# Row sums and normalisation reworked: head rows summed on GpSimd and seeded into PSUM, the last two stream groups split into pieces, two-instruction division

A Trainium2 kernel in raw Bass, reviewed for correctness before it was run.

## The reference

~~~python
import numpy as np
import jax
import jax.numpy as jnp
def _softmax(x, axis=-1):
    return jax.nn.softmax(x, axis=axis)
def _gelu(x):
    return jax.nn.gelu(x, approximate=True)
def _silu(x):
    return jax.nn.silu(x)
def _sigmoid(x):
    return jax.nn.sigmoid(x)
def _layernorm(x, axis=-1, eps=1e-05):
    m = jnp.mean(x, axis=axis, keepdims=True)
    v = jnp.var(x, axis=axis, keepdims=True)
    return (x - m) / jnp.sqrt(v + eps)
def _scatter_add(tgt, idx, src, axis=0):
    return tgt.at[idx].add(src)
def _segment_sum(src, seg, n):
    return jax.ops.segment_sum(src, seg, n)
kernel_name = 'mk_rec_standalone_d1_rec_r8_d2d627'
def setup_inputs(seed: int=0):
    np.random.seed(seed)
    _w = jnp.asarray
    def _rec_inputs():
        import jax
        import jax.numpy as jnp
        _rk = jax.random.key(seed)
        r_decade_idxs = jax.random.randint(jax.random.fold_in(_rk, 1), (512, 12), 0, 2, jnp.int32)
        r_movie_idxs = jax.random.randint(jax.random.fold_in(_rk, 2), (512, 7500), 0, 2, jnp.int32)
        r_category_idxs = jax.random.randint(jax.random.fold_in(_rk, 3), (512, 32), 0, 2, jnp.int32)
        r_person_idxs = jax.random.randint(jax.random.fold_in(_rk, 4), (512, 12500), 0, 2, jnp.int32)
        r_company_idxs = jax.random.randint(jax.random.fold_in(_rk, 5), (512, 2500), 0, 2, jnp.int32)
        return (r_decade_idxs, r_movie_idxs, r_category_idxs, r_person_idxs, r_company_idxs)
    r_decade_idxs, r_movie_idxs, r_category_idxs, r_person_idxs, r_company_idxs = _rec_inputs()
    def _L0_rec_setup():
        import jax, jax.numpy as jnp
        import numpy as np
        B = 256
        LF = 64
        N_DEC, N_MOV, N_CAT, N_PER, N_COM = (12, 7500, 32, 12500, 2500)
        def _norm_rows(emb, s):
            mask = s != 0
            safe = jnp.where(mask, s, jnp.ones_like(s))
            return jnp.where(mask[:, None], emb / safe[:, None], emb)
        key = jax.random.key(seed)
        ks = jax.random.split(key, 10)
        def multihot(k, n):
            return jax.random.randint(k, (B, n), 0, 2, dtype=jnp.int32)
        def weight(k, n):
            return jax.random.normal(k, (n, LF), dtype=jnp.float32) * 0.02
        return {'decade_idxs': multihot(ks[0], N_DEC), 'movie_idxs': multihot(ks[1], N_MOV), 'category_idxs': multihot(ks[2], N_CAT), 'person_idxs': multihot(ks[3], N_PER), 'company_idxs': multihot(ks[4], N_COM), 'W_dec': weight(ks[5], N_DEC), 'W_mov': weight(ks[6], N_MOV), 'W_cat': weight(ks[7], N_CAT), 'W_per': weight(ks[8], N_PER), 'W_com': weight(ks[9], N_COM)}
    _L0_rec_all = _L0_rec_setup()
    _L0_rec_in = {k: v for k, v in _L0_rec_all.items() if k in ('W_dec', 'W_mov', 'W_cat', 'W_per', 'W_com')}
    del _L0_rec_all
    return {'r_decade_idxs': r_decade_idxs, 'r_movie_idxs': r_movie_idxs, 'r_category_idxs': r_category_idxs, 'r_person_idxs': r_person_idxs, 'r_company_idxs': r_company_idxs, 'L0_rec_W_dec': _L0_rec_in['W_dec'], 'L0_rec_W_mov': _L0_rec_in['W_mov'], 'L0_rec_W_cat': _L0_rec_in['W_cat'], 'L0_rec_W_per': _L0_rec_in['W_per'], 'L0_rec_W_com': _L0_rec_in['W_com']}
def reference(r_decade_idxs, r_movie_idxs, r_category_idxs, r_person_idxs, r_company_idxs, L0_rec_W_dec, L0_rec_W_mov, L0_rec_W_cat, L0_rec_W_per, L0_rec_W_com):
    import jax
    import jax.numpy as jnp
    def _L0_rec_ref(decade_idxs, movie_idxs, category_idxs, person_idxs, company_idxs, W_dec, W_mov, W_cat, W_per, W_com):
        import jax, jax.numpy as jnp
        import numpy as np
        B = 256
        LF = 64
        N_DEC, N_MOV, N_CAT, N_PER, N_COM = (12, 7500, 32, 12500, 2500)
        def _norm_rows(emb, s):
            mask = s != 0
            safe = jnp.where(mask, s, jnp.ones_like(s))
            return jnp.where(mask[:, None], emb / safe[:, None], emb)
        d = decade_idxs.astype(jnp.float32)
        m = movie_idxs.astype(jnp.float32)
        c = category_idxs.astype(jnp.float32)
        p = person_idxs.astype(jnp.float32)
        q = company_idxs.astype(jnp.float32)
        decades = d @ W_dec
        decades = _norm_rows(decades, jnp.sum(d, axis=1))
        movies = m @ W_mov
        decades = _norm_rows(decades, jnp.sum(m, axis=1))
        categories = _norm_rows(c @ W_cat, jnp.sum(c, axis=1))
        persons = _norm_rows(p @ W_per, jnp.sum(p, axis=1))
        companies = _norm_rows(q @ W_com, jnp.sum(q, axis=1))
        return jnp.concatenate([decades, movies, categories, persons, companies], axis=1)
    y = _L0_rec_ref(r_decade_idxs, r_movie_idxs, r_category_idxs, r_person_idxs, r_company_idxs, L0_rec_W_dec, L0_rec_W_mov, L0_rec_W_cat, L0_rec_W_per, L0_rec_W_com)
    return y
_drawn_inputs = setup_inputs
def setup_inputs(seed=0):
    import zlib
    import numpy as np
    out = dict(_drawn_inputs(seed))
    spreads = {}
    factors = {'L0_rec_W_dec': 200.0, 'L0_rec_W_cat': 8.0, 'L0_rec_W_per': 200.0, 'L0_rec_W_com': 64.0}
    for name, (base, spread) in spreads.items():
        noise = np.random.default_rng([zlib.crc32(name.encode()), seed]).standard_normal(out[name].shape)
        drawn = base * np.exp(spread * noise) if base else spread * noise
        out[name] = jnp.asarray(drawn.astype(out[name].dtype))
    for name, factor in factors.items():
        out[name] = (out[name] * factor).astype(out[name].dtype)
    return out
~~~

## The kernel before

This version passed the check below.

~~~python
from contextlib import ExitStack
import concourse.bass as bass
from concourse import mybir
F32 = mybir.dt.float32
I32 = mybir.dt.int32
ALU = mybir.AluOpType
P = 128
BATCH = 512
HALF = BATCH // 2
FACTORS = 64
GROUP = 4
SLOTS = 4
GX = GROUP * BATCH
GW = GROUP * FACTORS
STREAMED = {"person": 12500, "company": 2500, "movie": 7500}
SMALL = {"decade": 12, "category": 32}
OUT_ORDER = ["decade", "movie", "category", "person", "company"]
def split_rows(rows):
    chunks, rest = divmod(rows, P)
    return chunks // GROUP, chunks % GROUP, rest
PLAN = {name: split_rows(rows) for name, rows in STREAMED.items()}
N_GROUPS = sum(g for g, _, _ in PLAN.values())
HEAD_AT = {}
_at = 0
for _name, (_, _extra, _) in PLAN.items():
    HEAD_AT[_name] = _at
    _at += _extra
N_HEAD = _at
SHORT = {**{name: rest for name, (_, _, rest) in PLAN.items()}, **SMALL}
SHORT_AT = {name: i for i, name in enumerate(SHORT)}
def build(nc, x_stream, w_stream, x_head, w_head, x_short, w_short, out):
    PERSON_ROUNDS = PLAN["person"][0] // SLOTS
    COMPANY_ROUND = PERSON_ROUNDS
    MOVIE_ROUND = COMPANY_ROUND + 1
    ROUNDS, TAIL = divmod(N_GROUPS, SLOTS)
    assert PLAN["person"][0] % SLOTS == 0 and PLAN["company"][0] == SLOTS and TAIL == 2
    LAST = N_GROUPS - 1
    with ExitStack() as ctx:
        def sb(name, shape, dt=F32):
            return ctx.enter_context(nc.sbuf_tensor(name, shape, dt))
        def psum(name, columns):
            return ctx.enter_context(nc.psum_tensor(name, [P, 512], F32))[:, 0:columns]
        def sem(name):
            return ctx.enter_context(nc.semaphore(name))
        idx_ring = sb("idx_ring", [P, SLOTS, GX], I32)
        idxf_ring = sb("idxf_ring", [P, SLOTS, GX])
        w_ring = sb("w_ring", [P, SLOTS, GW])
        idx_head = sb("idx_head", [P, N_HEAD * BATCH], I32)
        idxf_head = sb("idxf_head", [P, N_HEAD * BATCH])
        w_head_sb = sb("w_head_sb", [P, N_HEAD * FACTORS])
        idx_short = sb("idx_short", [P, len(SHORT), BATCH], I32)
        idxf_short = sb("idxf_short", [P, len(SHORT), BATCH])
        w_short_sb = sb("w_short_sb", [P, len(SHORT), FACTORS])
        ones = sb("ones", [P, FACTORS])
        running = {name: sb(f"running_{name}", [P, GX]) for name in PLAN}
        is_zero = sb("is_zero", [P, 2 * HALF])
        safe = sb("safe", [P, 2 * HALF])
        inverse = sb("inverse", [P, 2 * HALF])
        small_out = sb("small_out", [P, 2 * HALF])
        result = {name: sb(f"result_{name}", [P, HALF]) for name in ("person", "company", "movie", "decade")}
        emb_ps = {name: psum(f"emb_ps_{name}", HALF) for name in PLAN}
        sum_ps = {name: psum(f"sum_ps_{name}", HALF) for name in PLAN}
        small_ps = psum("small_ps", 2 * HALF)
        small_sum_ps = psum("small_sum_ps", 2 * HALF)
        idx_loaded = [sem(f"idx_loaded_{s}") for s in range(SLOTS)]
        w_loaded = [sem(f"w_loaded_{s}") for s in range(SLOTS)]
        chunk_loaded = [sem(f"chunk_loaded_{c}") for c in range(GROUP)]
        idx_head_loaded = sem("idx_head_loaded")
        w_head_loaded = sem("w_head_loaded")
        idx_short_loaded = sem("idx_short_loaded")
        w_short_loaded = sem("w_short_loaded")
        ones_set = sem("ones_set")
        head_converted = sem("head_converted")
        converted = sem("converted")
        chunk_converted = sem("chunk_converted")
        summed = sem("summed")
        head_summed = sem("head_summed")
        products = sem("products")
        folded = sem("folded")
        tail_folded = sem("tail_folded")
        row_sums = sem("row_sums")
        movie_done = sem("movie_done")
        step = sem("step")
        finished = {name: sem(f"finished_{name}") for name in OUT_ORDER}
        stored = sem("stored")
        block = ctx.enter_context(nc.Block())
        def is_first(g):
            return isinstance(g, int) and g == 0
        @block.sync
        def _(sp):
            def load_w(g, s):
                sp.dma_start(w_ring[:, s, :], w_stream[bass.ds(g, 1)].rearrange("o p w -> (o p) w")
                             ).then_inc(w_loaded[s], 16)
            def load(g, s):
                load_w(g, s)
                sp.dma_start(idx_ring[:, s, :], x_stream[bass.ds(g, 1)].rearrange("o p x -> (o p) x")
                             ).then_inc(idx_loaded[s], 16)
            def wait_slot(g):
                sp.wait_ge(products, g + 1 - SLOTS)
                sp.wait_ge(summed, g + 1 - SLOTS)
            for s in range(SLOTS):
                load(s, s)
            sp.dma_start(w_head_sb[:], w_head).then_inc(w_head_loaded, 16)
            sp.dma_start(idx_head[:], x_head).then_inc(idx_head_loaded, 16)
            with sp.Fori(1, ROUNDS) as r:
                for s in range(SLOTS):
                    wait_slot(r * SLOTS + s)
                    load(r * SLOTS + s, s)
            wait_slot(LAST - 1)
            load(LAST - 1, 0)
            wait_slot(LAST)
            load_w(LAST, 1)
            for c in range(GROUP):
                chunk = slice(c * BATCH, (c + 1) * BATCH)
                sp.dma_start(idx_ring[:, 1, chunk], x_stream[LAST, :, chunk]).then_inc(chunk_loaded[c], 16)
            def store(name, tile):
                sp.wait_ge(finished[name], 1)
                sp.dma_start(out[OUT_ORDER.index(name)], tile).then_inc(stored, 16)
            store("category", small_out[:, HALF:2 * HALF])
            for name in ("person", "company", "decade"):
                store(name, result[name][:])
            sp.wait_ge(stored, 16 * len(OUT_ORDER))
        @block.gpsimd
        def _(pool):
            nc.gpsimd.memset(ones[:], 1.0).then_inc(ones_set, 1)
            steps = 0
            for n, (name, groups) in enumerate((("person", COMPANY_ROUND * SLOTS), ("company", MOVIE_ROUND * SLOTS))):
                pool.wait_ge(summed, groups)
                pool.wait_ge(head_summed, 2 * (n + 1))
                width = GX
                while width > BATCH:
                    width //= 2
                    r = running[name]
                    nc.gpsimd.tensor_tensor(r[:, 0:width], r[:, 0:width], r[:, width:2 * width],
                                            ALU.add).then_inc(folded, 1)
                    steps += 1
                    pool.wait_ge(folded, steps)
        @block.scalar
        def _(act):
            for name, rows in SHORT.items():
                i = SHORT_AT[name]
                act.dma_start(idx_short[0:rows, i, :], x_short[name]).then_inc(idx_short_loaded, 16)
                act.dma_start(w_short_sb[0:rows, i, :], w_short[name]).then_inc(w_short_loaded, 16)
            def convert(r, s):
                act.wait_ge(idx_loaded[s], 16 * r + 16)
                if isinstance(r, int) and r == 0:
                    pass
                else:
                    act.wait_ge(products, r * SLOTS + s + 1 - SLOTS)
                nc.scalar.copy(idxf_ring[:, s, :], idx_ring[:, s, :]).then_inc(converted, 1)
            for s in range(SLOTS):
                convert(0, s)
            act.wait_ge(idx_short_loaded, 16 * len(SHORT))
            for name, rows in SHORT.items():
                i = SHORT_AT[name]
                nc.scalar.copy(idxf_short[0:rows, i, :], idx_short[0:rows, i, :]).then_inc(head_converted, 1)
            act.wait_ge(idx_head_loaded, 16)
            nc.scalar.copy(idxf_head[:], idx_head[:]).then_inc(head_converted, 1)
            with act.Fori(1, ROUNDS) as r:
                for s in range(SLOTS):
                    convert(r, s)
            convert(ROUNDS, 0)
            act.wait_ge(products, LAST + 1 - SLOTS)
            for c in range(GROUP):
                chunk = slice(c * BATCH, (c + 1) * BATCH)
                act.wait_ge(chunk_loaded[c], 16)
                nc.scalar.copy(idxf_ring[:, 1, chunk], idx_ring[:, 1, chunk]).then_inc(chunk_converted, 1)
            act.wait_ge(movie_done, 1)
            nc.scalar.copy(result["movie"][:], emb_ps["movie"]).then_inc(finished["movie"], 1)
            act.wait_ge(finished["movie"], 1)
            act.dma_start(out[OUT_ORDER.index("movie")], result["movie"][:]).then_inc(stored, 16)
        @block.vector
        def _(dve):
            steps = [0]
            def then(ins):
                steps[0] += 1
                ins.then_inc(step, 1)
                dve.wait_ge(step, steps[0])
            def add_group(name, r, s, opens=False):
                g = r * SLOTS + s
                dve.wait_ge(idx_loaded[s], 16 * r + 16)
                sums = running[name][:]
                if opens:
                    nc.vector.tensor_copy(sums, idx_ring[:, s, :]).then_inc(summed, 1)
                else:
                    dve.wait_ge(summed, g)
                    nc.vector.tensor_tensor(sums, sums, idx_ring[:, s, :], ALU.add).then_inc(summed, 1)
            def add_head(name, n, groups):
                _, extra, rest = PLAN[name]
                dve.wait_ge(summed, groups)
                dve.wait_ge(idx_head_loaded, 16)
                sums = running[name][:, 0:extra * BATCH]
                a = HEAD_AT[name] * BATCH
                nc.vector.tensor_tensor(sums, sums, idx_head[:, a:a + extra * BATCH],
                                        ALU.add).then_inc(head_summed, 1)
                dve.wait_ge(idx_short_loaded, 16 * len(SHORT))
                sums = running[name][0:rest, extra * BATCH:(extra + 1) * BATCH]
                nc.vector.tensor_tensor(sums, sums, idx_short[0:rest, SHORT_AT[name], :],
                                        ALU.add).then_inc(head_summed, 1)
                dve.wait_ge(head_summed, 2 * (n + 1))
            def invert(sums, columns):
                then(nc.vector.tensor_scalar(is_zero[:, 0:columns], sums, 0.0, None, ALU.is_equal))
                then(nc.vector.tensor_tensor(safe[:, 0:columns], sums, is_zero[:, 0:columns], ALU.add))
                then(nc.vector.reciprocal(inverse[:, 0:columns], safe[:, 0:columns]))
            def finish(name, n):
                dve.wait_ge(row_sums, n + 1)
                invert(sum_ps[name], HALF)
                nc.vector.tensor_tensor(result[name][:], emb_ps[name], inverse[:, 0:HALF],
                                        ALU.mult).then_inc(finished[name], 1)
                dve.wait_ge(finished[name], 1)
            for s in range(SLOTS):
                add_group("person", 0, s, opens=(s == 0))
            add_head("person", 0, SLOTS)
            with dve.Fori(1, PERSON_ROUNDS) as r:
                for s in range(SLOTS):
                    add_group("person", r, s)
            for s in range(SLOTS):
                add_group("company", COMPANY_ROUND, s, opens=(s == 0))
            add_head("company", 1, MOVIE_ROUND * SLOTS)
            dve.wait_ge(row_sums, 1)
            invert(small_sum_ps, 2 * HALF)
            nc.vector.tensor_tensor(small_out[:], small_ps, inverse[:], ALU.mult).then_inc(finished["category"], 1)
            dve.wait_ge(finished["category"], 1)
            for s in range(SLOTS):
                add_group("movie", MOVIE_ROUND, s, opens=(s == 0))
            add_head("movie", 2, (MOVIE_ROUND + 1) * SLOTS)
            finish("person", 1)
            with dve.Fori(MOVIE_ROUND + 1, ROUNDS - 1) as r:
                for s in range(SLOTS):
                    add_group("movie", r, s)
            for s in range(SLOTS):
                add_group("movie", ROUNDS - 1, s)
                if s == 0:
                    finish("company", 2)
            add_group("movie", ROUNDS, 0)
            dve.wait_ge(summed, LAST)
            sums = running["movie"]
            width = GX
            n = 0
            while width > BATCH:
                width //= 2
                nc.vector.tensor_tensor(sums[:, 0:width], sums[:, 0:width], sums[:, width:2 * width],
                                        ALU.add).then_inc(tail_folded, 1)
                n += 1
                dve.wait_ge(tail_folded, n)
            dve.wait_ge(row_sums, 4)
            invert(sum_ps["movie"], HALF)
            nc.vector.tensor_tensor(result["decade"][:], small_out[:, 0:HALF], inverse[:, 0:HALF],
                                    ALU.mult).then_inc(finished["decade"], 1)
        @block.tensor
        def _(pe):
            def multiply(ps, weights, idx, start=False, stop=False):
                for h in range(2):
                    last = nc.tensor.matmul(ps[h * FACTORS:(h + 1) * FACTORS, :], weights,
                                            idx[:, h * HALF:(h + 1) * HALF], start=start, stop=stop)
                return last
            def multiply_group(name, r, s, opens=False):
                pe.wait_ge(w_loaded[s], 16 * r + 16)
                pe.wait_ge(converted, r * SLOTS + s + 1)
                for c in range(GROUP):
                    last = multiply(emb_ps[name], w_ring[:, s, c * FACTORS:(c + 1) * FACTORS],
                                    idxf_ring[:, s, c * BATCH:(c + 1) * BATCH], start=opens and c == 0)
                last.then_inc(products, 1)
            def multiply_head(name, stop):
                _, extra, rest = PLAN[name]
                for c in range(extra):
                    h = HEAD_AT[name] + c
                    multiply(emb_ps[name], w_head_sb[:, h * FACTORS:(h + 1) * FACTORS],
                             idxf_head[:, h * BATCH:(h + 1) * BATCH])
                i = SHORT_AT[name]
                multiply(emb_ps[name], w_short_sb[0:rest, i, :], idxf_short[0:rest, i, :], stop=stop)
            def sum_rows(name, n):
                pe.wait_ge(folded, 2 * (n + 1))
                multiply(sum_ps[name], ones[:], running[name][:, 0:BATCH], start=True,
                         stop=True).then_inc(row_sums, 1)
            for s in range(SLOTS):
                multiply_group("person", 0, s, opens=(s == 0))
            pe.wait_ge(w_short_loaded, 16 * len(SHORT))
            pe.wait_ge(head_converted, 1 + len(SHORT))
            pe.wait_ge(ones_set, 1)
            for n, (name, rows) in enumerate(SMALL.items()):
                i = SHORT_AT[name]
                columns = slice(n * HALF, (n + 1) * HALF)
                multiply(small_ps[:, columns], w_short_sb[0:rows, i, :], idxf_short[0:rows, i, :],
                         start=True, stop=True)
                last = multiply(small_sum_ps[:, columns], ones[0:rows, :], idxf_short[0:rows, i, :],
                                start=True, stop=True)
            last.then_inc(row_sums, 1)
            pe.wait_ge(w_head_loaded, 16)
            with pe.Fori(1, PERSON_ROUNDS) as r:
                for s in range(SLOTS):
                    multiply_group("person", r, s)
            multiply_head("person", stop=True)
            for s in range(SLOTS):
                multiply_group("company", COMPANY_ROUND, s, opens=(s == 0))
            multiply_head("company", stop=True)
            sum_rows("person", 0)
            for s in range(SLOTS):
                multiply_group("movie", MOVIE_ROUND, s, opens=(s == 0))
            multiply_head("movie", stop=False)
            sum_rows("company", 1)
            with pe.Fori(MOVIE_ROUND + 1, ROUNDS) as r:
                for s in range(SLOTS):
                    multiply_group("movie", r, s)
            multiply_group("movie", ROUNDS, 0)
            pe.wait_ge(w_loaded[1], 16 * (ROUNDS + 1))
            for c in range(GROUP):
                if c == 1:
                    pe.wait_ge(tail_folded, 2)
                    multiply(sum_ps["movie"], ones[:], running["movie"][:, 0:BATCH])
                pe.wait_ge(chunk_converted, c + 1)
                idx = idxf_ring[:, 1, c * BATCH:(c + 1) * BATCH]
                last_sum = multiply(sum_ps["movie"], ones[:], idx, start=(c == 0), stop=(c == GROUP - 1))
                last = multiply(emb_ps["movie"], w_ring[:, 1, c * FACTORS:(c + 1) * FACTORS], idx,
                                stop=(c == GROUP - 1))
                if c == GROUP - 1:
                    last_sum.then_inc(row_sums, 1)
                    last.then_inc(movie_done, 1)
def kernel(r_decade_idxs, r_movie_idxs, r_category_idxs, r_person_idxs, r_company_idxs,
           L0_rec_W_dec, L0_rec_W_mov, L0_rec_W_cat, L0_rec_W_per, L0_rec_W_com):
    import numpy as np
    import concourse.bacc as bacc
    from concourse.bass_utils import run_bass_kernel_spmd
    idx = {"person": r_person_idxs, "company": r_company_idxs, "movie": r_movie_idxs,
           "decade": r_decade_idxs, "category": r_category_idxs}
    wts = {"person": L0_rec_W_per, "company": L0_rec_W_com, "movie": L0_rec_W_mov,
           "decade": L0_rec_W_dec, "category": L0_rec_W_cat}
    arrays = {}
    def pieces(rows_by_col):
        stream, head, short = [], [], {}
        for name, (groups, extra, rest) in PLAN.items():
            a = np.asarray(rows_by_col[name])
            n = groups * GROUP * P
            stream.append(a[:n].reshape(groups, P, GROUP * a.shape[1]))
            head.append(a[n:n + extra * P].reshape(P, extra * a.shape[1]))
            short[name] = np.ascontiguousarray(a[n + extra * P:])
        for name in SMALL:
            short[name] = np.ascontiguousarray(rows_by_col[name])
        return np.concatenate(stream), np.concatenate(head, axis=1), short
    x_stream, x_head, x_short = pieces({k: np.asarray(v).T for k, v in idx.items()})
    w_stream, w_head, w_short = pieces(wts)
    nc = bacc.Bacc("TRN2", target_bir_lowering=False, num_devices=1)
    def given(name, a):
        arrays[name] = a
        return nc.dram_tensor(name, a.shape, mybir.dt.from_np(a.dtype), kind="ExternalInput").ap()
    args = [given("x_stream", x_stream), given("w_stream", w_stream),
            given("x_head", x_head), given("w_head", w_head),
            {k: given(f"x_short_{k}", v) for k, v in x_short.items()},
            {k: given(f"w_short_{k}", v) for k, v in w_short.items()}]
    out = nc.dram_tensor("out", (len(OUT_ORDER), P, HALF), F32, kind="ExternalOutput").ap()
    build(nc, *args, out)
    r = run_bass_kernel_spmd(nc, [arrays], core_ids=[0])
    blocks = r.results[0]["out"].reshape(len(OUT_ORDER), 2, FACTORS, HALF)
    return np.ascontiguousarray(blocks.transpose(1, 3, 0, 2).reshape(BATCH, len(OUT_ORDER) * FACTORS))
~~~

## The change

The change takes load off VectorE. GpSimd adds each streamed table's leftover chunks and short rows into a `head_sum` tile, and TensorE opens that table's row-sum accumulation with it. The last two stream groups are loaded, converted and multiplied in pieces, so the tail of the movie table pipelines more finely. The zero-safe division becomes a reciprocal followed by one fused `min` with 1.0 and a multiply, because a multihot row sum is either 0 or at least 1.

~~~diff
--- before.py
+++ after.py
@@ -25,8 +25,9 @@
 for _name, (_, _extra, _) in PLAN.items():
     HEAD_AT[_name] = _at
     _at += _extra
 N_HEAD = _at
+HEAD_ADDS = {name: sum(e + 1 for _, e, _ in list(PLAN.values())[:i + 1]) for i, name in enumerate(PLAN)}
 SHORT = {**{name: rest for name, (_, _, rest) in PLAN.items()}, **SMALL}
 SHORT_AT = {name: i for i, name in enumerate(SHORT)}
 def build(nc, x_stream, w_stream, x_head, w_head, x_short, w_short, out):
     PERSON_ROUNDS = PLAN["person"][0] // SLOTS
@@ -34,8 +35,10 @@
     MOVIE_ROUND = COMPANY_ROUND + 1
     ROUNDS, TAIL = divmod(N_GROUPS, SLOTS)
     assert PLAN["person"][0] % SLOTS == 0 and PLAN["company"][0] == SLOTS and TAIL == 2
     LAST = N_GROUPS - 1
+    TAIL_PIECES = [(0, slice(a, a + GX // 2)) for a in (0, GX // 2)]
+    LAST_PIECES = [(1, slice(c * BATCH, (c + 1) * BATCH)) for c in range(GROUP)]
     with ExitStack() as ctx:
         def sb(name, shape, dt=F32):
             return ctx.enter_context(nc.sbuf_tensor(name, shape, dt))
         def psum(name, columns):
@@ -52,10 +55,9 @@
         idxf_short = sb("idxf_short", [P, len(SHORT), BATCH])
         w_short_sb = sb("w_short_sb", [P, len(SHORT), FACTORS])
         ones = sb("ones", [P, FACTORS])
         running = {name: sb(f"running_{name}", [P, GX]) for name in PLAN}
-        is_zero = sb("is_zero", [P, 2 * HALF])
-        safe = sb("safe", [P, 2 * HALF])
+        head_sum = {name: sb(f"head_sum_{name}", [P, BATCH]) for name in PLAN}
         inverse = sb("inverse", [P, 2 * HALF])
         small_out = sb("small_out", [P, 2 * HALF])
         result = {name: sb(f"result_{name}", [P, HALF]) for name in ("person", "company", "movie", "decade")}
         emb_ps = {name: psum(f"emb_ps_{name}", HALF) for name in PLAN}
@@ -63,30 +65,31 @@
         small_ps = psum("small_ps", 2 * HALF)
         small_sum_ps = psum("small_sum_ps", 2 * HALF)
         idx_loaded = [sem(f"idx_loaded_{s}") for s in range(SLOTS)]
         w_loaded = [sem(f"w_loaded_{s}") for s in range(SLOTS)]
-        chunk_loaded = [sem(f"chunk_loaded_{c}") for c in range(GROUP)]
+        piece_loaded = [sem(f"piece_loaded_{i}") for i in range(len(TAIL_PIECES + LAST_PIECES))]
         idx_head_loaded = sem("idx_head_loaded")
         w_head_loaded = sem("w_head_loaded")
         idx_short_loaded = sem("idx_short_loaded")
         w_short_loaded = sem("w_short_loaded")
         ones_set = sem("ones_set")
         head_converted = sem("head_converted")
         converted = sem("converted")
-        chunk_converted = sem("chunk_converted")
+        piece_converted = sem("piece_converted")
         summed = sem("summed")
         head_summed = sem("head_summed")
+        piece_summed = sem("piece_summed")
         products = sem("products")
         folded = sem("folded")
         tail_folded = sem("tail_folded")
         row_sums = sem("row_sums")
         movie_done = sem("movie_done")
-        step = sem("step")
+        inverted = sem("inverted")
         finished = {name: sem(f"finished_{name}") for name in OUT_ORDER}
         stored = sem("stored")
         block = ctx.enter_context(nc.Block())
-        def is_first(g):
-            return isinstance(g, int) and g == 0
+        def is_first_round(r):
+            return isinstance(r, int) and r == 0
         @block.sync
         def _(sp):
             def load_w(g, s):
                 sp.dma_start(w_ring[:, s, :], w_stream[bass.ds(g, 1)].rearrange("o p w -> (o p) w")
@@ -99,21 +102,24 @@
                 sp.wait_ge(products, g + 1 - SLOTS)
                 sp.wait_ge(summed, g + 1 - SLOTS)
             for s in range(SLOTS):
                 load(s, s)
+            for name, rows in SHORT.items():
+                i = SHORT_AT[name]
+                sp.dma_start(idx_short[0:rows, i, :], x_short[name]).then_inc(idx_short_loaded, 16)
+                sp.dma_start(w_short_sb[0:rows, i, :], w_short[name]).then_inc(w_short_loaded, 16)
             sp.dma_start(w_head_sb[:], w_head).then_inc(w_head_loaded, 16)
             sp.dma_start(idx_head[:], x_head).then_inc(idx_head_loaded, 16)
             with sp.Fori(1, ROUNDS) as r:
                 for s in range(SLOTS):
                     wait_slot(r * SLOTS + s)
                     load(r * SLOTS + s, s)
-            wait_slot(LAST - 1)
-            load(LAST - 1, 0)
-            wait_slot(LAST)
-            load_w(LAST, 1)
-            for c in range(GROUP):
-                chunk = slice(c * BATCH, (c + 1) * BATCH)
-                sp.dma_start(idx_ring[:, 1, chunk], x_stream[LAST, :, chunk]).then_inc(chunk_loaded[c], 16)
+            for i, (s, columns) in enumerate(TAIL_PIECES + LAST_PIECES):
+                if columns.start == 0:
+                    wait_slot(ROUNDS * SLOTS + s)
+                    load_w(ROUNDS * SLOTS + s, s)
+                sp.dma_start(idx_ring[:, s, columns], x_stream[ROUNDS * SLOTS + s, :, columns]
+                             ).then_inc(piece_loaded[i], 16)
             def store(name, tile):
                 sp.wait_ge(finished[name], 1)
                 sp.dma_start(out[OUT_ORDER.index(name)], tile).then_inc(stored, 16)
             store("category", small_out[:, HALF:2 * HALF])
@@ -122,12 +128,27 @@
             sp.wait_ge(stored, 16 * len(OUT_ORDER))
         @block.gpsimd
         def _(pool):
             nc.gpsimd.memset(ones[:], 1.0).then_inc(ones_set, 1)
+            pool.wait_ge(head_converted, 1 + len(SHORT))
+            added = 0
+            for name, (_, extra, rest) in PLAN.items():
+                chunks = [idxf_head[:, h * BATCH:(h + 1) * BATCH]
+                          for h in range(HEAD_AT[name], HEAD_AT[name] + extra)]
+                total = head_sum[name]
+                nc.gpsimd.tensor_copy(total[:], chunks[0]).then_inc(head_summed, 1)
+                for chunk in chunks[1:]:
+                    added += 1
+                    pool.wait_ge(head_summed, added)
+                    nc.gpsimd.tensor_tensor(total[:], total[:], chunk, ALU.add).then_inc(head_summed, 1)
+                added += 1
+                pool.wait_ge(head_summed, added)
+                nc.gpsimd.tensor_tensor(total[0:rest, :], total[0:rest, :], idxf_short[0:rest, SHORT_AT[name], :],
+                                        ALU.add).then_inc(head_summed, 1)
+                added += 1
             steps = 0
-            for n, (name, groups) in enumerate((("person", COMPANY_ROUND * SLOTS), ("company", MOVIE_ROUND * SLOTS))):
+            for name, groups in (("person", COMPANY_ROUND * SLOTS), ("company", MOVIE_ROUND * SLOTS)):
                 pool.wait_ge(summed, groups)
-                pool.wait_ge(head_summed, 2 * (n + 1))
                 width = GX
                 while width > BATCH:
                     width //= 2
                     r = running[name]
@@ -136,17 +157,11 @@
                     steps += 1
                     pool.wait_ge(folded, steps)
         @block.scalar
         def _(act):
-            for name, rows in SHORT.items():
-                i = SHORT_AT[name]
-                act.dma_start(idx_short[0:rows, i, :], x_short[name]).then_inc(idx_short_loaded, 16)
-                act.dma_start(w_short_sb[0:rows, i, :], w_short[name]).then_inc(w_short_loaded, 16)
             def convert(r, s):
                 act.wait_ge(idx_loaded[s], 16 * r + 16)
-                if isinstance(r, int) and r == 0:
-                    pass
-                else:
+                if not is_first_round(r):
                     act.wait_ge(products, r * SLOTS + s + 1 - SLOTS)
                 nc.scalar.copy(idxf_ring[:, s, :], idx_ring[:, s, :]).then_inc(converted, 1)
             for s in range(SLOTS):
                 convert(0, s)
@@ -158,25 +173,19 @@
             nc.scalar.copy(idxf_head[:], idx_head[:]).then_inc(head_converted, 1)
             with act.Fori(1, ROUNDS) as r:
                 for s in range(SLOTS):
                     convert(r, s)
-            convert(ROUNDS, 0)
-            act.wait_ge(products, LAST + 1 - SLOTS)
-            for c in range(GROUP):
-                chunk = slice(c * BATCH, (c + 1) * BATCH)
-                act.wait_ge(chunk_loaded[c], 16)
-                nc.scalar.copy(idxf_ring[:, 1, chunk], idx_ring[:, 1, chunk]).then_inc(chunk_converted, 1)
+            for i, (s, columns) in enumerate(TAIL_PIECES + LAST_PIECES):
+                if columns.start == 0:
+                    act.wait_ge(products, ROUNDS * SLOTS + s + 1 - SLOTS)
+                act.wait_ge(piece_loaded[i], 16)
+                nc.scalar.copy(idxf_ring[:, s, columns], idx_ring[:, s, columns]).then_inc(piece_converted, 1)
             act.wait_ge(movie_done, 1)
             nc.scalar.copy(result["movie"][:], emb_ps["movie"]).then_inc(finished["movie"], 1)
             act.wait_ge(finished["movie"], 1)
             act.dma_start(out[OUT_ORDER.index("movie")], result["movie"][:]).then_inc(stored, 16)
         @block.vector
         def _(dve):
-            steps = [0]
-            def then(ins):
-                steps[0] += 1
-                ins.then_inc(step, 1)
-                dve.wait_ge(step, steps[0])
             def add_group(name, r, s, opens=False):
                 g = r * SLOTS + s
                 dve.wait_ge(idx_loaded[s], 16 * r + 16)
                 sums = running[name][:]
@@ -184,70 +193,53 @@
                     nc.vector.tensor_copy(sums, idx_ring[:, s, :]).then_inc(summed, 1)
                 else:
                     dve.wait_ge(summed, g)
                     nc.vector.tensor_tensor(sums, sums, idx_ring[:, s, :], ALU.add).then_inc(summed, 1)
-            def add_head(name, n, groups):
-                _, extra, rest = PLAN[name]
-                dve.wait_ge(summed, groups)
-                dve.wait_ge(idx_head_loaded, 16)
-                sums = running[name][:, 0:extra * BATCH]
-                a = HEAD_AT[name] * BATCH
-                nc.vector.tensor_tensor(sums, sums, idx_head[:, a:a + extra * BATCH],
-                                        ALU.add).then_inc(head_summed, 1)
-                dve.wait_ge(idx_short_loaded, 16 * len(SHORT))
-                sums = running[name][0:rest, extra * BATCH:(extra + 1) * BATCH]
-                nc.vector.tensor_tensor(sums, sums, idx_short[0:rest, SHORT_AT[name], :],
-                                        ALU.add).then_inc(head_summed, 1)
-                dve.wait_ge(head_summed, 2 * (n + 1))
-            def invert(sums, columns):
-                then(nc.vector.tensor_scalar(is_zero[:, 0:columns], sums, 0.0, None, ALU.is_equal))
-                then(nc.vector.tensor_tensor(safe[:, 0:columns], sums, is_zero[:, 0:columns], ALU.add))
-                then(nc.vector.reciprocal(inverse[:, 0:columns], safe[:, 0:columns]))
+            def divide(out_tile, features, sums, columns, done):
+                nc.vector.reciprocal(inverse[:, 0:columns], sums).then_inc(inverted, 1)
+                inversions[0] += 1
+                dve.wait_ge(inverted, inversions[0])
+                nc.vector.scalar_tensor_tensor(out=out_tile, in0=inverse[:, 0:columns], scalar=1.0, in1=features,
+                                               op0=ALU.min, op1=ALU.mult).then_inc(done, 1)
             def finish(name, n):
                 dve.wait_ge(row_sums, n + 1)
-                invert(sum_ps[name], HALF)
-                nc.vector.tensor_tensor(result[name][:], emb_ps[name], inverse[:, 0:HALF],
-                                        ALU.mult).then_inc(finished[name], 1)
+                divide(result[name][:], emb_ps[name], sum_ps[name], HALF, finished[name])
                 dve.wait_ge(finished[name], 1)
+            inversions = [0]
             for s in range(SLOTS):
                 add_group("person", 0, s, opens=(s == 0))
-            add_head("person", 0, SLOTS)
             with dve.Fori(1, PERSON_ROUNDS) as r:
                 for s in range(SLOTS):
                     add_group("person", r, s)
             for s in range(SLOTS):
                 add_group("company", COMPANY_ROUND, s, opens=(s == 0))
-            add_head("company", 1, MOVIE_ROUND * SLOTS)
             dve.wait_ge(row_sums, 1)
-            invert(small_sum_ps, 2 * HALF)
-            nc.vector.tensor_tensor(small_out[:], small_ps, inverse[:], ALU.mult).then_inc(finished["category"], 1)
+            divide(small_out[:], small_ps, small_sum_ps, 2 * HALF, finished["category"])
             dve.wait_ge(finished["category"], 1)
             for s in range(SLOTS):
                 add_group("movie", MOVIE_ROUND, s, opens=(s == 0))
-            add_head("movie", 2, (MOVIE_ROUND + 1) * SLOTS)
             finish("person", 1)
             with dve.Fori(MOVIE_ROUND + 1, ROUNDS - 1) as r:
                 for s in range(SLOTS):
                     add_group("movie", r, s)
             for s in range(SLOTS):
                 add_group("movie", ROUNDS - 1, s)
                 if s == 0:
                     finish("company", 2)
-            add_group("movie", ROUNDS, 0)
-            dve.wait_ge(summed, LAST)
             sums = running["movie"]
-            width = GX
-            n = 0
-            while width > BATCH:
-                width //= 2
-                nc.vector.tensor_tensor(sums[:, 0:width], sums[:, 0:width], sums[:, width:2 * width],
-                                        ALU.add).then_inc(tail_folded, 1)
-                n += 1
-                dve.wait_ge(tail_folded, n)
+            dve.wait_ge(summed, ROUNDS * SLOTS)
+            two, one = sums[:, 0:2 * BATCH], sums[:, 0:BATCH]
+            nc.vector.tensor_tensor(two, two, sums[:, 2 * BATCH:4 * BATCH], ALU.add).then_inc(tail_folded, 1)
+            dve.wait_ge(tail_folded, 1)
+            for i, (s, columns) in enumerate(TAIL_PIECES):
+                dve.wait_ge(piece_loaded[i], 16)
+                if i > 0:
+                    dve.wait_ge(piece_summed, i)
+                nc.vector.tensor_tensor(two, two, idx_ring[:, s, columns], ALU.add).then_inc(piece_summed, 1)
+            dve.wait_ge(piece_summed, len(TAIL_PIECES))
+            nc.vector.tensor_tensor(one, one, sums[:, BATCH:2 * BATCH], ALU.add).then_inc(tail_folded, 1)
             dve.wait_ge(row_sums, 4)
-            invert(sum_ps["movie"], HALF)
-            nc.vector.tensor_tensor(result["decade"][:], small_out[:, 0:HALF], inverse[:, 0:HALF],
-                                    ALU.mult).then_inc(finished["decade"], 1)
+            divide(result["decade"][:], small_out[:, 0:HALF], sum_ps["movie"], HALF, finished["decade"])
         @block.tensor
         def _(pe):
             def multiply(ps, weights, idx, start=False, stop=False):
                 for h in range(2):
@@ -260,9 +252,11 @@
                 for c in range(GROUP):
                     last = multiply(emb_ps[name], w_ring[:, s, c * FACTORS:(c + 1) * FACTORS],
                                     idxf_ring[:, s, c * BATCH:(c + 1) * BATCH], start=opens and c == 0)
                 last.then_inc(products, 1)
-            def multiply_head(name, stop):
+            def multiply_head(name, adds, stop):
+                pe.wait_ge(head_summed, adds)
+                multiply(sum_ps[name], ones[:], head_sum[name][:], start=True)
                 _, extra, rest = PLAN[name]
                 for c in range(extra):
                     h = HEAD_AT[name] + c
                     multiply(emb_ps[name], w_head_sb[:, h * FACTORS:(h + 1) * FACTORS],
@@ -270,10 +264,9 @@
                 i = SHORT_AT[name]
                 multiply(emb_ps[name], w_short_sb[0:rest, i, :], idxf_short[0:rest, i, :], stop=stop)
             def sum_rows(name, n):
                 pe.wait_ge(folded, 2 * (n + 1))
-                multiply(sum_ps[name], ones[:], running[name][:, 0:BATCH], start=True,
-                         stop=True).then_inc(row_sums, 1)
+                multiply(sum_ps[name], ones[:], running[name][:, 0:BATCH], stop=True).then_inc(row_sums, 1)
             for s in range(SLOTS):
                 multiply_group("person", 0, s, opens=(s == 0))
             pe.wait_ge(w_short_loaded, 16 * len(SHORT))
             pe.wait_ge(head_converted, 1 + len(SHORT))
@@ -289,34 +282,35 @@
             pe.wait_ge(w_head_loaded, 16)
             with pe.Fori(1, PERSON_ROUNDS) as r:
                 for s in range(SLOTS):
                     multiply_group("person", r, s)
-            multiply_head("person", stop=True)
+            multiply_head("person", HEAD_ADDS["person"], stop=True)
             for s in range(SLOTS):
                 multiply_group("company", COMPANY_ROUND, s, opens=(s == 0))
-            multiply_head("company", stop=True)
+            multiply_head("company", HEAD_ADDS["company"], stop=True)
             sum_rows("person", 0)
             for s in range(SLOTS):
                 multiply_group("movie", MOVIE_ROUND, s, opens=(s == 0))
-            multiply_head("movie", stop=False)
+            multiply_head("movie", HEAD_ADDS["movie"], stop=False)
             sum_rows("company", 1)
             with pe.Fori(MOVIE_ROUND + 1, ROUNDS) as r:
                 for s in range(SLOTS):
                     multiply_group("movie", r, s)
-            multiply_group("movie", ROUNDS, 0)
-            pe.wait_ge(w_loaded[1], 16 * (ROUNDS + 1))
-            for c in range(GROUP):
-                if c == 1:
+            for i, (s, columns) in enumerate(TAIL_PIECES + LAST_PIECES):
+                if columns.start == 0:
+                    pe.wait_ge(w_loaded[s], 16 * (ROUNDS + 1))
+                if i == len(TAIL_PIECES + LAST_PIECES) - 1:
                     pe.wait_ge(tail_folded, 2)
                     multiply(sum_ps["movie"], ones[:], running["movie"][:, 0:BATCH])
-                pe.wait_ge(chunk_converted, c + 1)
-                idx = idxf_ring[:, 1, c * BATCH:(c + 1) * BATCH]
-                last_sum = multiply(sum_ps["movie"], ones[:], idx, start=(c == 0), stop=(c == GROUP - 1))
-                last = multiply(emb_ps["movie"], w_ring[:, 1, c * FACTORS:(c + 1) * FACTORS], idx,
-                                stop=(c == GROUP - 1))
-                if c == GROUP - 1:
-                    last_sum.then_inc(row_sums, 1)
-                    last.then_inc(movie_done, 1)
+                pe.wait_ge(piece_converted, i + 1)
+                for c in range(columns.start // BATCH, columns.stop // BATCH):
+                    idx = idxf_ring[:, s, c * BATCH:(c + 1) * BATCH]
+                    ends = (s, c) == (1, GROUP - 1)
+                    if s == 1:
+                        last_sum = multiply(sum_ps["movie"], ones[:], idx, stop=ends)
+                    last = multiply(emb_ps["movie"], w_ring[:, s, c * FACTORS:(c + 1) * FACTORS], idx, stop=ends)
+            last_sum.then_inc(row_sums, 1)
+            last.then_inc(movie_done, 1)
 def kernel(r_decade_idxs, r_movie_idxs, r_category_idxs, r_person_idxs, r_company_idxs,
            L0_rec_W_dec, L0_rec_W_mov, L0_rec_W_cat, L0_rec_W_per, L0_rec_W_com):
     import numpy as np
     import concourse.bacc as bacc
~~~

## The check

The check is the build for the chip, then a run in the instruction-level simulator with its race detector on. The run must end, and the outputs must be finite and agree with the reference within bounds. The ways it can end:

A. it passes
B. a data race: two accesses to the same memory (SBUF, PSUM or DRAM) that nothing orders, a PSUM bank conflict among them
C. a semaphore race: a wait that different increments can meet, or an increment or clear that is not ordered with a wait and can change what the wait sees
D. deadlock or hang: instructions wait on each other for ever, whether the build finds the cycle, the simulator stops, or the run times out
E. NaN or inf turns up in an output or on the way
F. wrong values: finite, but they differ from the reference by more than the check allows
G. a read of memory that was never written or still holds another tile's data, or an access out of bounds
H. the build refuses the kernel: no space, an operand or instruction that the hardware rules do not allow, or a check of the builder such as low-precision accumulation
I. the chip stops the program with an error

## The review, before the run

The numbers are person (24 groups, 1 extra, 84 rest), company (4, 3, 68) and movie (14, 2, 76). So `N_GROUPS`=42, `ROUNDS`=10, `N_HEAD`=6, and the tail groups are 40 and 41.

**`head_summed`.** Each table gives one copy, `extra - 1` adds and one short add, so 2, 4 and 3 increments. The cumulative counts are 2, 6 and 9, equal to `HEAD_ADDS`. Pool waits at 1, 3, 4, 5, 7 and 8, each time for every increment issued so far, so each in-place add sees its predecessor. The Trainium skill's "GPSIMD Engine Reference" says consecutive Pool instructions do not synchronise the cores. The next table's copy is issued without a wait, but into another tile. All increments come from one engine in order, so PE's `pe.wait_ge(head_summed, adds)` has one meaning. Pool's inputs are covered by `pool.wait_ge(head_converted, 1 + len(SHORT))`, which is all 6 ACT copies. They are never rewritten.

**Row-sum banks.** Eight PSUM tensors fill eight banks, so no accumulation group shares a bank. `multiply_head` opens `sum_ps[name]` with `start=True`, and `sum_rows` adds with no start. The two halves lie in disjoint quadrants, so neither start clears the other. Movie opens in its head, takes four chunks of group 41 and the folded `running["movie"]`, and stops at `(s, c) == (1, 3)`. DVE reads after `row_sums` reaches 2, 3 and 4; the small sums give 1.

**Coverage of the movie sum.** `running` holds groups 28 to 39. The fold to 1024 columns precedes two 1024-column pieces of group 40, so chunks 0 and 1, then 2 and 3, land on matching batch columns. The last fold makes `tail_folded` 2, and PE waits for 2. Group 41, two head chunks and 76 short rows complete 7500.

**Tail ring reuse.** `wait_slot(40)` and `wait_slot(41)` need `products` and `summed` at 37 and 38; both reach 40 in the loops. `products` implies that ACT's conversion of the old slot is complete. ACT waits for 37 and 38 before overwriting `idxf_ring`. Each `piece_loaded[i]` gets one 16. `piece_converted` reaches 6, and `w_loaded[0]` and `w_loaded[1]` reach 176 = 16·11. `idx_loaded` ends at 160, its largest remaining wait.

**DVE hazards.** `inverse` is reused four times. The first three uses end with a wait on `finished[...]`, and `inverted` orders each reciprocal before its reader. Every piece add into `two` waits for the one before. Pool folds person and company only after `summed` reaches 24 and 28, and `add_head` no longer writes those tiles.

**Deadlock.** Pool's head work needs only ACT and the early DMAs. PE's `folded` waits need `summed` at 24 and 28, which DVE reaches before its `row_sums` waits. The tail fold needs `summed` at 40 and the loads of group 40, released at 37. No cycle appears.

**Moved loads.** The short loads now go out on SP. Their waits still ask for the full 80.

**Space and operands.** SBUF comes to about 153 KiB per partition. `scalar_tensor_tensor` takes at most one PSUM input, as the Trainium skill's "VectorE: DVE Perf Modes" and "PSUM — Partial Sum Buffer" pages allow: `inverse` is in SBUF, and `features` is PSUM or `small_out`. All operands start at partition 0.

**Numerics.** For a sum of at least 1 the reciprocal is at most 1 and `min` changes nothing. For a sum of 0 the reciprocal would be inf, `min` returns 1, and the embedding passes through as in the reference.

**Least trusted place.** `nc.vector.reciprocal(inverse[:, 0:columns], sums)` has lost its zero guard. A decade row has 12 random bits, so one of 512 rows is all zero with probability 1 − (1 − 1/4096)^512, about 12%. Even then the final output stays finite; only a check on intermediate values would object. The other sums cannot realistically be zero.

Chances: A 85%, B 2%, C 2%, D 1%, E 6%, F 1%, G 1%, H 2%, I 0%.

Forecast: A.

## The result

The version passed the check.

## Why

The version passed, so the orderings below held in the simulator. Every "would have" is reasoning from the code and was not run.

**Head sums on GpSimd.** Each table copies one chunk, adds `extra - 1` more, then adds the short rows. With extras of 1, 3 and 2, that is 2, 4 and 3 increments, or 2, 6 and 9 in total. `HEAD_ADDS` computes the same totals, and PE takes them in `pe.wait_ge(head_summed, adds)`. A total one too low would have let PE read `head_sum` during the short-row add. One too high would have borrowed the next table's copy as its signal, and for movie it would have hung. The copy writes all 128 partitions, so the partial add on `total[0:rest, :]` leaves nothing unwritten.

**Inputs to those sums.** `pool.wait_ge(head_converted, 1 + len(SHORT))` waits for all six ACT copies, and neither `idxf_head` nor `idxf_short` is written again. Without that wait, GpSimd could read memory that was never written.

**One accumulation, opened elsewhere.** `multiply(sum_ps[name], ones[:], head_sum[name][:], start=True)` now opens the row sum. `sum_rows` lost its `start=True`, and so did the first chunk of the last group. Had `sum_rows` kept it, on the chip the head rows would have vanished from the person and company sums, giving wrong finite values. The two halves of a product write partitions 0–63 and 64–127. They share no quadrant, so one half's start does not clear the other. The eight PSUM tensors take eight banks.

**The movie tail.** `running["movie"]` holds groups 28 to 39. It is folded to 1024 columns before the two pieces of group 40 are added, and 1024 is a multiple of `BATCH`, so columns still match batch rows. The second fold raises `tail_folded` to 2, and PE waits for exactly that. Group 41 goes straight through PE under `if s == 1`. Without that test, group 40 would have been counted twice.

**Reuse of the ring.** The tail no longer raises `products`, `summed`, `idx_loaded` or `converted`, and nothing later waits for the missing counts. The old contents of slots 0 and 1 are released by `wait_slot(ROUNDS * SLOTS + s)` at 37 and 38. ACT waits for the same `products` counts before overwriting `idxf_ring`. The weight semaphores of both slots reach 16·11, which is what PE asks for.

**`running` for person and company.** GpSimd folds in place after `summed` reaches 24 and 28. The old extra wait on `head_summed` could go because VectorE no longer adds head rows into these tiles.

**Division.** A row sum is 0 or at least 1. The `min` with 1.0 leaves 1/sum alone and turns the infinity expected at 0 into 1, as the reference's mask does. With a plain multiply, an all-zero decade row would have given zero times infinity. `inverted` orders the reciprocal before its reader, and each earlier use of `inverse` ends with a wait on `finished`.

**What is not settled.** The result does not say whether the checked inputs held an all-zero row. If they did not, the path through 1/0 was never exercised. The check lists a NaN or inf "on the way" under E, so an infinity in `inverse` alone could have counted as a failure; no run shown tests that. No run with a wait removed is shown, so the need for each wait rests on reading.

## On a chip

The pass leaves open what the chip's reciprocal returns for an input of 0 and whether `min` with 1.0 then yields 1; nothing shown states either. It also says nothing about speed, so whether moving the head sums to GpSimd pays off is not run. The in-place GpSimd adds and folds wait on their predecessors' semaphores. The Trainium skill's "GPSIMD Engine Reference" asks for such a wait where a Pool instruction reads partitions that a different core wrote; here each core reads only its own partitions, so the waits are at least as strong as that rule.

## The review in hindsight

The review forecast A, and that was right. Two steps decided it. It counted `head_summed` as 2, 6 and 9 against `HEAD_ADDS` and against every Pool wait. It also followed the `start=True` that moved from `sum_rows` into `multiply_head`, bank by bank and half by half. The count of movie rows, from groups 28 to 39 through pieces of 40 and 41 to the head and short rows, closed a further way to wrong values.

It placed its least trust in the reciprocal without a zero guard and gave E 6%. The probability of about 12% for an all-zero decade row is worked out correctly; the finite result through `min` follows if the reciprocal of 0 is positive infinity, which nothing shown states. Nothing shown states whether the data held an all-zero row.

Two sentences are loose. "Eight PSUM tensors fill eight banks, so no accumulation group shares a bank" overlooks that decade and category share the banks of `small_ps` and `small_sum_ps`; each of their products is a single start-and-stop matmul per half on its own columns, so nothing is lost. "All operands start at partition 0" holds for the division it stands beside, but the second half of every matmul writes from partition 64. The version passed the check, build included, with those operands, so the conclusion does not suffer.

## What to carry to other kernels

When a partial sum moves to another engine and becomes the opener of a PSUM accumulation, check that in each quadrant it writes the first matmul issued into that accumulation carries the start, that every later contributor has lost it, and that no other start falls in that bank and quadrant while the accumulation is open. Recount the new semaphore from its increments, table by table, and compare each wait with the running total. When a loop's tail leaves the common counters, list every remaining wait on those counters and confirm that none needs a count the tail used to supply.
